# Multi-head masked graph attention with residual sum and layer normalization

A Trainium2 kernel in raw Bass, and a series of changes to it. Each change is traced through the code, then its result is given.

The kernel computes eight attention heads over 2048 nodes, adds their projected values to the input in `y_acc`, and applies a layer norm at the end. The first block projects the keys and values of head 0 while the vector engine builds mask tiles 0 to 3 from `adj` in four chunks each, and `sp` stores them in `m_dram`; the second block builds the other twelve tiles during head 0 and reloads masks through the four banks of `m_sb`. Each of the 128 steps handles one tile of 128 rows of one head: the tensor engine makes scores into PSUM banks, `score` adds the mask into `t_p`, the scalar engine takes the exponential, and transposed probabilities multiply the values. Matrix operands are split into a high and a low part, the high part by the scalar engine and the low part by the vector engine or GpSimd. Inside a block, order between engines and DMAs comes from explicit semaphores, among them `m_chunk` for finished mask chunks and `m_stored`, raised by 16 for each mask store.

## The inputs

The reference program's inputs, by name, type and shape:

~~~text
x: float32 [2048, 256]
adj: float32 [2048, 2048]
L0_gnn_Wq: float32 [256, 2048]
L0_gnn_Wk: float32 [256, 2048]
L0_gnn_Wv: float32 [256, 2048]
L0_gnn_Wout: float32 [2048, 256]
~~~

## The kernel

This version passes the check below.

~~~python
from contextlib import ExitStack
import concourse.bass as bass
from concourse import mybir
F32 = mybir.dt.float32
F32R = mybir.dt.float32r
ALU = mybir.AluOpType
ACT = mybir.ActivationFunctionType
AX_X = mybir.AxisListType.X
P = 128
BANK = 512
HI, LO = 0, 1
BIG = 2.0 ** 100
FLOOR = -1.0e6
NO_FLOOR = -(2.0 ** 120)
LOWEST = -3.0e38
EPS = 1e-5
def columns(w, c, size):
    return w.rearrange("(k p) n -> p k n", p=P)[:, :, bass.ds(c * size, size)]
def graph_attention_layernorm(nc, x, adj, wq, wk, wv, wout, out):
    N, D = x.shape
    H = wq.shape[1] // D
    C = N // (N // H)
    R = N // H
    KC = D // P
    HALVES = R // P
    TILES = C * HALVES
    BANKS = N // BANK
    TPB = BANK // P
    SCALE = float(D) ** -0.5
    assert C == H and KC == 2 and HALVES == 2 and BANKS == 4 and BANK == KC * R
    with ExitStack() as ctx:
        def sem(name):
            return ctx.enter_context(nc.semaphore(name))
        def sbuf(name, shape, dt=F32, where=ctx):
            return where.enter_context(nc.sbuf_tensor(name, shape, dt))
        m_dram = nc.dram_tensor("m_dram", [TILES, P, N], F32, kind="Internal").ap()
        y_acc = sbuf("y_acc", [P, TILES, D])
        ident = sbuf("ident", [P, P])
        k0 = sbuf("k0", [P, 2, KC, N], F32R)
        v0 = sbuf("v0", [P, TILES, 2, D], F32R)
        q_split = sbuf("q_split", [P, 2, KC, R], F32R)
        vt_split = sbuf("vt_split", [P, 2, KC, R], F32R)
        w_split = {n: sbuf(n, [P, 2, KC, D], F32R) for n in ("w_q", "w_k", "w_v")}
        before = ExitStack()
        raw_x, raw_wout = [], None
        for what in ("x0", "x1", "wout"):
            sbuf("high_of_" + what, [P, KC, D], where=before)
            raw_wout = sbuf("raw_" + what, [P, KC, D], where=before)
            raw_x.append(raw_wout)
        raw_x.pop()
        before.close()
        xt = [sbuf(f"xt{par}", [P, 2, KC, D], F32R) for par in range(2)]
        w_out = sbuf("w_out", [P, 2, KC, D], F32R)
        raw = {n: sbuf("raw_" + n, [P, KC, D]) for n in ("w_q", "w_k", "w_v")}
        m_sb = sbuf("m_sb", [P, BANKS, BANK])
        t_p = sbuf("t_p", [P, N])
        zero_mark = sbuf("zero_mark", [P, BANK], mybir.dt.uint8)
        small = sbuf("small", [P, 160])
        taken = [0]
        def part_of_small(n):
            taken[0] += n
            return small[:, taken[0] - n:taken[0]]
        bank_max = part_of_small(BANKS + 1)
        neg_max, row_sum, floor_exp, denom, rdenom = (part_of_small(1) for _ in range(5))
        chunk_count = part_of_small(BANKS)
        count = part_of_small(TILES)
        no_mask = part_of_small(TILES + 1)
        bn = part_of_small(6)
        mean_var = part_of_small(2 * TILES).rearrange("p (t s) -> p t s", s=2)
        var_eps, std, rstd, newton = (part_of_small(TILES) for _ in range(4))
        bank = [ctx.enter_context(nc.psum_tensor(f"bank{b}", [P, BANK], F32)) for b in range(8)]
        score_bank, pt_bank, y_bank, proj_bank = bank[0:4], bank[4:6], bank[6], bank[7]
        x_loaded, xt_turned, xt_hi, xt_lo = sem("x_loaded"), sem("xt_turned"), sem("xt_hi"), sem("xt_lo")
        wout_loaded, wout_hi, wout_lo = sem("wout_loaded"), sem("wout_hi"), sem("wout_lo")
        y_init = sem("y_init")
        m_loaded = [sem(f"m_loaded{b}") for b in range(BANKS)]
        q_done, k_done, vt_done, v_done = sem("q_done"), sem("k_done"), sem("vt_done"), sem("v_done")
        q_hi, k_hi, vt_hi, v_hi = sem("q_hi"), sem("k_hi"), sem("vt_hi"), sem("v_hi")
        q_lo, k_lo, vt_lo, v_lo = sem("q_lo"), sem("k_lo"), sem("vt_lo"), sem("v_lo")
        scores_done, scored = sem("scores_done"), sem("scored")
        w_hi = {n: sem("hi_" + n) for n in raw}
        w_lo = {n: sem("lo_" + n) for n in raw}
        raw_loaded = {n: sem("loaded_raw_" + n) for n in raw}
        adj_loaded = [sem(f"adj_loaded{i}") for i in range(BANKS)]
        marked, m_chunk, counted, m_stored = sem("marked"), sem("m_chunk"), sem("counted"), sem("m_stored")
        floor_copied, max_ready, exp_done, floor_done = (sem("floor_copied"), sem("max_ready"), sem("exp_done"),
                                                         sem("floor_done"))
        denom_ready, rdenom_ready = sem("denom_ready"), sem("rdenom_ready")
        floors_ready = sem("floors_ready")
        turned, pt_hi, pt_lo = sem("turned"), sem("pt_hi"), sem("pt_lo")
        y_done, y_half, y_added = sem("y_done"), sem("y_half"), sem("y_added")
        adj_rows = adj.rearrange("(f p c) j -> c f p j", f=HALVES, c=C)
        x_tokens = x.rearrange("(f p c) e -> f p c e", f=HALVES, c=C)
        out_tokens = out.rearrange("(f p c) e -> f p c e", f=HALVES, c=C)
        y_tokens = y_acc[:].rearrange("p (c f) e -> p f c e", f=HALVES)
        TERMS = [(a, b, k) for k in range(KC) for a, b in ((HI, HI), (HI, LO), (LO, HI))]
        def project(dst, left, right):
            for o in range(2):
                for i, (a, b, k) in enumerate(TERMS):
                    mm = nc.tensor.matmul(dst[:, o * R:(o + 1) * R], left[:, a, k, o * P:(o + 1) * P],
                                          right[:, b, k, :], start=(i == 0), stop=(i == len(TERMS) - 1))
            return mm
        def scores(k_both, f, b):
            for i, (a, kk, k) in enumerate(TERMS):
                mm = nc.tensor.matmul(score_bank[b][:], q_split[:, a, k, f * P:(f + 1) * P],
                                      k_both[:, kk, k, b * BANK:(b + 1) * BANK],
                                      start=(i == 0), stop=(i == len(TERMS) - 1))
            mm.then_inc(scores_done, 1)
        def turn_x(pe, par, bank_of_x, loads):
            pe.wait_ge(x_loaded, loads)
            for kc in range(KC):
                for f in range(HALVES):
                    mm = nc.tensor.transpose(bank_of_x[:, kc * R + f * P:kc * R + (f + 1) * P],
                                             raw_x[par][:, f, kc * P:(kc + 1) * P], ident[:])
            mm.then_inc(xt_turned, 1)
        def hi_of(act, done, value, dst, src, hi_sem, scale=1.0):
            act.wait_ge(done, value)
            nc.scalar.activation(dst, src, ACT.Copy, scale=scale).then_inc(hi_sem, 1)
        def exp_tile(act, value):
            act.wait_ge(max_ready, value)
            nc.scalar.activation(t_p[:], t_p[:], ACT.Exp, bias=neg_max, scale=1.0,
                                 accum_out=row_sum).then_inc(exp_done, 1)
            nc.scalar.activation(floor_exp, bank_max[:, BANKS:BANKS + 1], ACT.Exp, bias=neg_max,
                                 scale=1.0).then_inc(floor_done, 1)
        def hi_w(act, name, src, loads_sem, loads, used, uses):
            act.wait_ge(loads_sem, loads)
            if uses is not None:
                act.wait_ge(used, uses)
            nc.scalar.activation(w_split[name][:, HI], src, ACT.Copy).then_inc(w_hi[name], 1)
        def hi_wout(act, pieces):
            act.wait_ge(wout_loaded, pieces * 16)
            nc.scalar.activation(w_out[:, HI], raw_wout[:], ACT.Copy).then_inc(wout_hi, 1)
        def lo_w(pool, name, src, value):
            pool.wait_ge(w_hi[name], value)
            nc.gpsimd.tensor_tensor(w_split[name][:, LO], src, w_split[name][:, HI].bitcast(F32),
                                    ALU.subtract).then_inc(w_lo[name], 1)
        def lo_wout(pool, value):
            pool.wait_ge(wout_hi, value)
            nc.gpsimd.tensor_tensor(w_out[:, LO], raw_wout[:], w_out[:, HI].bitcast(F32),
                                    ALU.subtract).then_inc(wout_lo, 1)
        def lo_of(dve, hi_sem, value, dst, hi, src, lo_sem, scale=None):
            dve.wait_ge(hi_sem, value)
            if scale is None:
                ins = nc.vector.tensor_tensor(dst, src, hi.bitcast(F32), ALU.subtract)
            else:
                ins = nc.vector.scalar_tensor_tensor(out=dst, in0=src, scalar=scale, in1=hi.bitcast(F32),
                                                     op0=ALU.mult, op1=ALU.subtract)
            ins.then_inc(lo_sem, 1)
        def score(b, tile):
            if b == 0:
                nc.vector.tensor_scalar(bank_max[:, BANKS:BANKS + 1], no_mask[:, bass.ds(tile, 1)], FLOOR, None,
                                        ALU.add).then_inc(floor_copied, 1)
            nc.vector.tensor_tensor_reduce(out=t_p[:, b * BANK:(b + 1) * BANK], in0=score_bank[b][:],
                                           in1=m_sb[:, b, :], scale=2.0, scalar=LOWEST, op0=ALU.add,
                                           op1=ALU.max, accum_out=bank_max[:, b:b + 1]).then_inc(scored, 1)
        def row_max(dve, value, floors):
            dve.wait_ge(floor_copied, floors)
            dve.wait_ge(scored, value)
            nc.vector.tensor_reduce(neg_max, bank_max, AX_X, ALU.max, negate=True).then_inc(max_ready, 1)
        def build_chunk(dve, v, q):
            rows = BANK // C
            goal = m_sb[:].rearrange("p b k -> p (b k)") if isinstance(v, int) and v == 0 else m_build[:]
            s4 = v * BANKS if isinstance(v, int) else dve.snap(v * BANKS)
            dve.wait_ge(adj_loaded[q], v * 16 + 16)
            if not (isinstance(v, int) and v == 0 and q == 0):
                dve.wait_ge(m_chunk, s4 + q if q else s4)
            nc.vector.tensor_scalar(zero_mark[:], adj_chunk[q][:], 0.0, None, ALU.is_equal, ALU.add,
                                    accum_out=chunk_count[:, q:q + 1]).then_inc(marked, 1)
            dve.wait_ge(marked, s4 + (q + 1))
            if q == 0 and not (isinstance(v, int) and v <= 1):
                dve.wait_ge(m_stored, v * 16)
            nc.vector.scalar_tensor_tensor(
                out=goal.rearrange("p (c r) -> p c r", c=C)[:, :, q * rows:(q + 1) * rows],
                in0=zero_mark[:].rearrange("p (r c) -> p c r", c=C), scalar=-BIG,
                in1=adj_chunk[q][:].rearrange("p (r c) -> p c r", c=C),
                op0=ALU.mult, op1=ALU.add).then_inc(m_chunk, 1)
            if q == BANKS - 1:
                nc.vector.tensor_reduce(count[:, bass.ds(v, 1)], chunk_count, AX_X, ALU.add).then_inc(counted, 1)
                dve.wait_ge(counted, v + 1)
                nc.vector.tensor_scalar(no_mask[:, bass.ds(v, 1)], count[:, bass.ds(v, 1)], 0.0, NO_FLOOR,
                                        ALU.is_equal, ALU.mult).then_inc(floors_ready, 1)
        def k_part(k_both, part, c):
            return k_both[:, part, :, bass.ds(c * R, R)]
        def v_part(v_both, part, c):
            return v_both[:, bass.ds(c * HALVES, HALVES), part, :]
        def halves(bank_ap):
            return bank_ap[:].rearrange("p (o r) -> p o r", o=2)
        def rows_of(w, h):
            return w[bass.ds(h * R, R), :].rearrange("(a p) e -> p a e", p=P)
        def load_x(sp, par, h):
            sp.dma_start(raw_x[par][:], rows_of(x, h)).then_inc(x_loaded, 16)
        def load_wout(sp, h):
            sp.dma_start(raw_wout[:], rows_of(wout, h)).then_inc(wout_loaded, 16)
        def load_raw(sp, name, c):
            w = {"w_q": wq, "w_k": wk, "w_v": wv}[name]
            sp.dma_start(raw[name][:], columns(w, c, D)).then_inc(raw_loaded[name], 16)
        def load_adj(sp, q, c, f):
            sp.dma_start(adj_chunk[q][:], adj_rows[c, f][:, q * BANK:(q + 1) * BANK]).then_inc(adj_loaded[q], 16)
        def store_m(sp, tile):
            made = m_sb[:].rearrange("p b k -> p (b k)") if isinstance(tile, int) and tile == 0 else m_build[:]
            sp.dma_start(m_dram[tile], made).then_inc(m_stored, 16)
        def load_m(sp, b, tile):
            sp.dma_start(m_sb[:, b, :], m_dram[tile][:, b * BANK:(b + 1) * BANK]).then_inc(m_loaded[b], 16)
        early = ExitStack()
        places, adj_chunk = [], []
        def place():
            places.append(sbuf(f"place{len(places)}", [P, KC, D], where=early))
        for row in range(2 * KC):
            for _ in range(N // BANK - 1):
                place()
            adj_chunk.append(sbuf(f"adj_chunk{row}", [P, BANK], where=early))
        for _ in range(TILES - BANKS):
            place()
        m_build = sbuf("m_build", [P, N], where=early)
        early.close()
        k1 = sbuf("k1", [P, 2, KC, N], F32R)
        v1 = sbuf("v1", [P, TILES, 2, D], F32R)
        PT_SLOTS = 2
        pt = [sbuf(f"pt_{'hl'[part]}", [P, PT_SLOTS, BANK], F32R) for part in (HI, LO)]
        EARLY_TILES = 4
        early_w = {("w_v", c): places[2 * c] for c in range(C)}
        early_w.update({("w_k", c): places[2 * c + 1] for c in range(C)})
        early_w["w_q", 0] = places[2 * C]
        early_loaded = {key: sem("loaded_early_%s%d" % key) for key in early_w}
        ident_ready, ident_filled, no_mask_copied = sem("ident_ready"), sem("ident_filled"), sem("no_mask_copied")
        w_src = {"w_k": wk, "w_q": wq, "w_v": wv}
        k_bank, vt_banks, x_banks, v_bank = score_bank[0], pt_bank, score_bank[1:3], proj_bank
        with nc.Block() as block:
            @block.sync
            def _(sp):
                def load_early(name, c):
                    sp.dma_start(early_w[name, c][:], columns(w_src[name], c, D)).then_inc(early_loaded[name, c], 16)
                load_x(sp, 0, 0)
                load_early("w_v", 0)
                load_early("w_k", 0)
                load_wout(sp, 0)
                load_early("w_v", 1)
                for q in range(BANKS // 2):
                    load_adj(sp, q, 0, 0)
                load_early("w_k", 1)
                sp.wait_ge(x_loaded, 16)
                load_x(sp, 1, 1)
                for q in range(BANKS // 2, BANKS):
                    load_adj(sp, q, 0, 0)
                for c in range(2, C):
                    load_early("w_v", c)
                    load_early("w_k", c)
                load_early("w_q", 0)
                load_raw(sp, "w_q", 1)
                load_raw(sp, "w_k", 0)
                load_raw(sp, "w_v", 0)
                for t in range(EARLY_TILES):
                    for q in range(BANKS):
                        sp.wait_ge(m_chunk, t * BANKS + q + 1)
                        load_adj(sp, q, (t + 1) // 2, (t + 1) % 2)
                    store_m(sp, t)
                sp.wait_ge(v_done, C)
                load_wout(sp, 1)
                sp.wait_ge(m_stored, 16 * 2)
                for b in range(BANKS):
                    sp.wait_ge(scored, b + 1)
                    load_m(sp, b, 1)
                for f in range(HALVES):
                    sp.dma_start(y_tokens[:, f], x_tokens[f]).then_inc(y_init, 16)
            @block.gpsimd
            def _(pool):
                nc.gpsimd.memset(t_p[:, 0:P], 1.0).then_inc(ident_filled, 1)
                pool.wait_ge(ident_filled, 1)
                nc.gpsimd.affine_select(out=ident[:], in_=t_p[:, 0:P], compare_op=ALU.is_equal, fill=0.0, base=0,
                                        pattern=[[-1, P]], channel_multiplier=1).then_inc(ident_ready, 1)
                lo_w(pool, "w_v", early_w["w_v", 0][:], 1)
                lo_w(pool, "w_k", early_w["w_k", 0][:], 1)
                lo_w(pool, "w_v", early_w["w_v", 1][:], 2)
                lo_wout(pool, 1)
                for c in range(1, C):
                    lo_w(pool, "w_k", early_w["w_k", c][:], c + 1)
                    if c + 1 < C:
                        lo_w(pool, "w_v", early_w["w_v", c + 1][:], c + 2)
                lo_w(pool, "w_q", early_w["w_q", 0][:], 1)
            @block.scalar
            def _(act):
                def hi_early(name, c, used):
                    hi_w(act, name, early_w[name, c][:], early_loaded[name, c], 16, used, c if c else None)
                def hi_x(c):
                    hi_of(act, xt_turned, c + 1, xt[c][:, HI], halves(x_banks[c]), xt_hi)
                hi_x(0)
                hi_early("w_v", 0, vt_done)
                hi_early("w_k", 0, k_done)
                hi_early("w_v", 1, vt_done)
                hi_of(act, vt_done, 1, vt_split[:, HI], halves(vt_banks[0]), vt_hi)
                hi_wout(act, 1)
                for c in range(C):
                    hi_of(act, k_done, c + 1, k_part(k0, HI, c), halves(k_bank), k_hi)
                    if c + 1 < C:
                        hi_early("w_k", c + 1, k_done)
                    if c + 2 < C:
                        hi_early("w_v", c + 2, vt_done)
                    act.wait_ge(v_done, c + 1)
                    if c + 1 < C:
                        hi_of(act, vt_done, c + 2, vt_split[:, HI], halves(vt_banks[(c + 1) % 2]), vt_hi)
                    hi_of(act, v_done, c + 1, v_part(v0, HI, c), halves(v_bank), v_hi)
                    if c == 1:
                        hi_x(1)
                    if c == C - 2:
                        hi_early("w_q", 0, q_done)
                hi_of(act, q_done, 1, q_split[:, HI], halves(y_bank), q_hi, SCALE / 2)
                exp_tile(act, 1)
            @block.vector
            def _(dve):
                def lo_x(c):
                    lo_of(dve, xt_hi, c + 1, xt[c][:, LO], xt[c][:, HI], halves(x_banks[c]), xt_lo)
                lo_x(0)
                lo_of(dve, vt_hi, 1, vt_split[:, LO], vt_split[:, HI], halves(vt_banks[0]), vt_lo)
                for c in range(C):
                    lo_of(dve, k_hi, c + 1, k_part(k0, LO, c), k_part(k0, HI, c), halves(k_bank), k_lo)
                    build_chunk(dve, c // 2, 2 * (c % 2))
                    if c + 1 < C:
                        lo_of(dve, vt_hi, c + 2, vt_split[:, LO], vt_split[:, HI], halves(vt_banks[(c + 1) % 2]), vt_lo)
                    lo_of(dve, v_hi, c + 1, v_part(v0, LO, c), v_part(v0, HI, c), halves(v_bank), v_lo)
                    if c == 1:
                        lo_x(1)
                    if c == C - 1:
                        lo_of(dve, q_hi, 1, q_split[:, LO], q_split[:, HI], halves(y_bank), y_added, SCALE / 2)
                    build_chunk(dve, c // 2, 2 * (c % 2) + 1)
                nc.vector.tensor_copy(no_mask[:, TILES:TILES + 1], no_mask[:, 0:1]).then_inc(no_mask_copied, 1)
                for b in range(BANKS):
                    dve.wait_ge(scores_done, b + 1)
                    score(b, 0)
                row_max(dve, BANKS, 1)
            @block.tensor
            def _(pe):
                def early_vt(c):
                    pe.wait_ge(w_lo["w_v"], c + 1)
                    if c >= 2:
                        pe.wait_ge(vt_lo, c - 1)
                    project(vt_banks[c % 2], w_split["w_v"], xt[0]).then_inc(vt_done, 1)
                pe.wait_ge(ident_ready, 1)
                turn_x(pe, 0, x_banks[0], 16)
                pe.wait_ge(xt_lo, 1)
                early_vt(0)
                for c in range(C):
                    pe.wait_ge(w_lo["w_k"], c + 1)
                    if c >= 1:
                        pe.wait_ge(k_lo, c)
                    project(k_bank, w_split["w_k"], xt[0]).then_inc(k_done, 1)
                    if c + 1 < C:
                        early_vt(c + 1)
                    if c == 0:
                        pe.wait_ge(wout_lo, 1)
                    if c == C - 1:
                        pe.wait_ge(w_lo["w_q"], 1)
                        project(y_bank, w_split["w_q"], xt[0]).then_inc(q_done, 1)
                    pe.wait_ge(vt_lo, c + 1)
                    if c >= 1:
                        pe.wait_ge(v_lo, c)
                    project(v_bank, vt_split, w_out).then_inc(v_done, 1)
                    if c == 1:
                        turn_x(pe, 1, x_banks[1], 32)
                pe.wait_ge(k_lo, C)
                pe.wait_ge(xt_lo, 2)
                pe.wait_ge(y_added, 1)
                for b in range(BANKS):
                    scores(k0, 0, b)
        k_split, v_split = [k0, k1], [v0, v1]
        bn_ready, mv_ready, ln_var, ln_std = sem("bn_ready"), sem("mv_ready"), sem("ln_var"), sem("ln_std")
        ln_step, normed, stored = sem("ln_step"), sem("normed"), sem("stored")
        BUILD_BLOCKS = (TILES - EARLY_TILES) // HALVES
        def at(eng, value):
            return value if isinstance(value, int) else eng.snap(value)
        def heads(eng, block_steps, unroll_last=False):
            def one_head(par, h, has_next, more_x):
                block_steps(par, h, 0, has_next, more_x, False)
                with eng.Fori(1, C - 1) as c:
                    block_steps(par, h, c, has_next, more_x, False)
                block_steps(par, h, C - 1, has_next, more_x, False)
            block_steps(0, 0, 0, True, True, True)
            with eng.Fori(1, BUILD_BLOCKS) as c:
                block_steps(0, 0, c, True, True, True)
            for c in range(BUILD_BLOCKS, C):
                block_steps(0, 0, c, True, True, False)
            with eng.Fori(0, (H - 3) // 2) as pair:
                for par in (1, 0):
                    one_head(par, eng.snap(pair * 2 + (2 - par)), True, True)
            one_head(1, H - 3, True, True)
            one_head(0, H - 2, True, False)
            if unroll_last:
                for c in range(C):
                    block_steps(1, H - 1, c, False, False, False)
            else:
                one_head(1, H - 1, False, False)
        def place_of(eng, h, c):
            if isinstance(h, int):
                n = h * C + c if isinstance(c, int) else eng.snap(c + h * C)
            else:
                n = eng.snap(h * C + c)
            return n, isinstance(c, int) and c == 0, isinstance(c, int) and c == C - 1
        with nc.Block() as block:
            @block.sync
            def _(sp):
                def build_loads(c, f, more_adj):
                    v = c * 2 + (EARLY_TILES + f)
                    for q in range(BANKS):
                        sp.wait_ge(m_chunk, v * BANKS + (q + 1))
                        if more_adj or f == 0:
                            load_adj(sp, q, c + (EARLY_TILES // 2 + f), 1 - f)
                    sp.wait_ge(m_stored, v * 16)
                    store_m(sp, v)
                def block_steps(par, h, c, has_next, more_x, builds, more_adj=True):
                    n, opens, closes = place_of(sp, h, c)
                    s4 = at(sp, n * 8)
                    if isinstance(h, int) and h == 0 and isinstance(c, int) and c == C - 2:
                        sp.wait_ge(m_stored, 16 * TILES)
                    for f in range(HALVES):
                        if has_next or not closes:
                            first = at(sp, s4 + (4 * f + 5))
                            for b in range(BANKS):
                                sp.wait_ge(scored, first + b)
                                load_m(sp, b, f if closes else c * 2 + (f + 2))
                        if f == 0:
                            if has_next or not (isinstance(c, int) and c >= C - 2):
                                sp.wait_ge(w_lo["w_q"], n + 2)
                                load_raw(sp, "w_q", (c + 2) % C if isinstance(c, int) else c + 2)
                            if has_next and (more_x or not closes):
                                for name in ("w_k", "w_v"):
                                    sp.wait_ge(w_lo[name], n + (C + 1))
                                    load_raw(sp, name, (c + 1) % C if isinstance(c, int) else c + 1)
                            if more_x and isinstance(c, int) and c == C - 2:
                                sp.wait_ge(q_done, n + 2)
                                load_x(sp, par, h + 2)
                        if builds:
                            build_loads(c, f, more_adj)
                    if more_x and closes:
                        sp.wait_ge(v_done, n + (C + 1))
                        load_wout(sp, h + 2)
                def one_head(par, h, has_next, more_x):
                    with sp.Fori(0, C - 2) as c:
                        block_steps(par, h, c, has_next, more_x, False)
                    for c in range(C - 2, C):
                        block_steps(par, h, c, has_next, more_x, False)
                with sp.Fori(0, BUILD_BLOCKS - 1) as c:
                    block_steps(0, 0, c, True, True, True)
                block_steps(0, 0, BUILD_BLOCKS - 1, True, True, True, more_adj=False)
                for c in range(BUILD_BLOCKS, C):
                    block_steps(0, 0, c, True, True, False)
                with sp.Fori(0, (H - 3) // 2) as pair:
                    for par in (1, 0):
                        one_head(par, sp.snap(pair * 2 + (2 - par)), True, True)
                one_head(1, H - 3, True, True)
                one_head(0, H - 2, True, False)
                one_head(1, H - 1, False, False)
                for c in range(0, C, 2):
                    sp.wait_ge(normed, HALVES * (c + 2))
                    for f in range(HALVES):
                        sp.dma_start(out_tokens[f][:, c:c + 2], y_tokens[:, f, c:c + 2]).then_inc(stored, 16)
                sp.wait_ge(stored, 16 * TILES // 2)
            @block.tensor
            def _(pe):
                def turn(g):
                    for j in range(TPB):
                        mm = nc.tensor.transpose(pt_bank[g % 2][:, j * P:(j + 1) * P],
                                                 t_p[:, (TPB * g + j) * P:(TPB * g + j + 1) * P], ident[:])
                    mm.then_inc(turned, 1)
                def values(par, g, tiles=range(TPB)):
                    for j in tiles:
                        v = v_split[par][:, TPB * g + j]
                        hi_v = (y_bank[:], pt[HI][:, g % PT_SLOTS, j * P:(j + 1) * P], v.rearrange("p s d -> p (s d)"))
                        lo_v = (y_bank[:, 0:D], pt[LO][:, g % PT_SLOTS, j * P:(j + 1) * P], v[:, HI])
                        if g == 0 and j == 0:
                            nc.tensor.matmul(*hi_v, start=True, stop=False)
                            mm = nc.tensor.matmul(*lo_v, start=False, stop=False)
                        else:
                            nc.tensor.matmul(*lo_v, start=False, stop=False)
                            mm = nc.tensor.matmul(*hi_v, start=False, stop=(g == BANKS - 1 and j == TPB - 1))
                    return mm
                def step(par, f, h, n, has_next, more_x, opens, closes):
                    s4 = at(pe, n * 8 + 4 * f)
                    s1 = n * 2 + f
                    has_scores = has_next or not (closes and f == 1)
                    has_q = f == 0 and (has_next or not closes)
                    for g in range(BANKS):
                        if g == 0:
                            pe.wait_ge(exp_done, s1 + 1)
                        turn(g)
                        if has_scores:
                            if g == 0 and f == 1:
                                pe.wait_ge(q_lo, n + 1)
                                if closes:
                                    pe.wait_ge(k_lo, n + (C + 1))
                            pe.wait_ge(scored, s4 + (g + 1))
                            scores(k_split[1 - par if closes and f == 1 else par], 1 - f, g)
                        if g == 1:
                            pe.wait_ge(pt_lo, s4 + 1)
                            pe.wait_ge(y_added, s1 + 1)
                            if f == 0:
                                pe.wait_ge(v_lo, n + C if has_next else H * C)
                            if f == 0 and closes and more_x:
                                turn_x(pe, par, proj_bank, h * 16 + 48)
                            values(par, 0)
                            if has_next and f == 1:
                                pe.wait_ge(w_lo["w_v"], n + (C + 1))
                                pe.wait_ge(k_lo, n + (C + 1))
                                project(proj_bank, w_split["w_v"], xt[1 - par]).then_inc(vt_done, 1)
                        if g == 2:
                            pe.wait_ge(pt_lo, s4 + 2)
                            values(par, 1)
                    if has_q:
                        pe.wait_ge(w_lo["w_q"], n + 2)
                        if closes and more_x:
                            pe.wait_ge(xt_lo, h + 3)
                        if not has_next:
                            pe.wait_ge(q_lo, n)
                        project(proj_bank, w_split["w_q"], xt[1 - par if closes else par]).then_inc(q_done, 1)
                    pe.wait_ge(pt_lo, s4 + 3)
                    values(par, 2)
                    if f == 0:
                        pe.wait_ge(pt_lo, s4 + 4)
                        values(par, 3, range(TPB // 2))
                    if has_next and f == 0:
                        pe.wait_ge(w_lo["w_k"], n + (C + 1))
                        pe.wait_ge(q_lo, n + 1)
                        project(proj_bank, w_split["w_k"], xt[1 - par]).then_inc(k_done, 1)
                    if has_next and f == 1:
                        pe.wait_ge(vt_lo, n + (C + 1))
                        if opens:
                            pe.wait_ge(wout_lo, h + 2)
                        project(proj_bank, vt_split, w_out).then_inc(v_done, 1)
                    if f == 1:
                        pe.wait_ge(pt_lo, s4 + 4)
                    values(par, 3, range(TPB // 2 if f == 0 else 0, TPB)).then_inc(y_done, 1)
                def block_steps(par, h, c, has_next, more_x, builds):
                    n, opens, closes = place_of(pe, h, c)
                    for f in range(HALVES):
                        step(par, f, h, n, has_next, more_x, opens, closes)
                heads(pe, block_steps)
            @block.gpsimd
            def _(pool):
                def block_steps(par, h, c, has_next, more_x, builds):
                    n, opens, closes = place_of(pool, h, c)
                    if has_next or not closes:
                        lo_w(pool, "w_q", raw["w_q"][:], n + 2)
                    if has_next:
                        lo_w(pool, "w_k", raw["w_k"][:], n + (C + 1))
                        lo_w(pool, "w_v", raw["w_v"][:], n + (C + 1))
                    if has_next and opens:
                        lo_wout(pool, h + 2)
                heads(pool, block_steps)
            @block.scalar
            def _(act):
                def block_steps(par, h, c, has_next, more_x, builds):
                    n, opens, closes = place_of(act, h, c)
                    def hi_next(name, used, uses):
                        hi_w(act, name, raw[name][:], raw_loaded[name], n * 16 + 16, used, uses)
                    for f in range(HALVES):
                        s4 = at(act, n * 8 + 4 * f)
                        for g in range(BANKS):
                            hi_of(act, turned, s4 + (g + 1), pt[HI][:, g % PT_SLOTS, :], pt_bank[g % 2][:], pt_hi)
                            if f == 0:
                                if g == 0 and (has_next or not closes):
                                    hi_next("w_q", q_done, n + 1)
                                if g == 1 and has_next:
                                    hi_next("w_k", k_done, n + C)
                                if g == 2 and has_next:
                                    hi_next("w_v", vt_done, n + C)
                                if g == 1 and closes and more_x:
                                    hi_of(act, xt_turned, h + 3, xt[par][:, HI], halves(proj_bank), xt_hi)
                                if g == 3 and opens and has_next:
                                    hi_wout(act, h + 2)
                            if g == 1 and f == 1 and has_next:
                                hi_of(act, vt_done, n + (C + 1), vt_split[:, HI], halves(proj_bank), vt_hi)
                        if f == 0 and (has_next or not closes):
                            hi_of(act, q_done, n + 2, q_split[:, HI], halves(proj_bank), q_hi, SCALE / 2)
                        if has_next or not (closes and f == 1):
                            exp_tile(act, n * 2 + (f + 2))
                        if has_next and f == 0:
                            hi_of(act, k_done, n + (C + 1), k_part(k_split[1 - par], HI, c), halves(proj_bank), k_hi)
                        if has_next and f == 1:
                            hi_of(act, v_done, n + (C + 1), v_part(v_split[1 - par], HI, c), halves(proj_bank), v_hi)
                heads(act, block_steps)
                act.wait_ge(ln_var, 1)
                nc.scalar.activation(std, var_eps, ACT.Sqrt).then_inc(ln_std, 1)
            @block.vector
            def _(dve):
                def step(par, f, h, n, c, has_next, more_x, builds, opens, closes):
                    s4 = at(dve, n * 8 + 4 * f)
                    s1 = at(dve, n * 2 + f)
                    has_scores = has_next or not (closes and f == 1)
                    for g in range(BANKS):
                        if has_scores:
                            dve.wait_ge(scores_done, s4 + (5 + g))
                            dve.wait_ge(m_loaded[g], s1 * 16 + 16)
                        lo_of(dve, pt_hi, s4 + (g + 1), pt[LO][:, g % PT_SLOTS, :], pt[HI][:, g % PT_SLOTS, :],
                              pt_bank[g % 2][:], pt_lo)
                        if has_scores:
                            score(g, c * HALVES + (f + 1))
                        if g == 0:
                            dve.wait_ge(exp_done, s1 + 1)
                            dve.wait_ge(floor_done, s1 + 1)
                            nc.vector.scalar_tensor_tensor(out=denom, in0=floor_exp,
                                                           scalar=count[:, bass.ds(c * HALVES + f, 1)], in1=row_sum,
                                                           op0=ALU.mult, op1=ALU.add).then_inc(denom_ready, 1)
                            dve.wait_ge(denom_ready, s1 + 1)
                            nc.vector.reciprocal(rdenom, denom).then_inc(rdenom_ready, 1)
                        if builds and g == 2:
                            v = dve.snap(c * HALVES + (f + EARLY_TILES))
                            build_chunk(dve, v, 0)
                        if g == 1 and f == 0 and closes and more_x:
                            lo_of(dve, xt_hi, h + 3, xt[par][:, LO], xt[par][:, HI], halves(proj_bank), xt_lo)
                        if g == 1 and f == 1 and has_next:
                            lo_of(dve, vt_hi, n + (C + 1), vt_split[:, LO], vt_split[:, HI],
                                  halves(proj_bank), vt_lo)
                    if has_scores:
                        row_max(dve, s4 + 8, s1 + 2)
                    if f == 0 and (has_next or not closes):
                        lo_of(dve, q_hi, n + 2, q_split[:, LO], q_split[:, HI], halves(proj_bank), q_lo, SCALE / 2)
                    if builds:
                        build_chunk(dve, v, 1)
                        build_chunk(dve, v, 2)
                    if has_next and f == 0:
                        lo_of(dve, k_hi, n + (C + 1), k_part(k_split[1 - par], LO, c), k_part(k_split[1 - par], HI, c),
                              halves(proj_bank), k_lo)
                    if has_next and f == 1:
                        lo_of(dve, v_hi, n + (C + 1), v_part(v_split[1 - par], LO, c), v_part(v_split[1 - par], HI, c),
                              halves(proj_bank), v_lo)
                    if builds:
                        build_chunk(dve, v, 3)
                    tile = c * HALVES + f
                    y = y_acc[:, tile, :] if isinstance(tile, int) else \
                        y_acc[:, bass.ds(tile, 1), :].rearrange("p a d -> p (a d)")
                    if isinstance(h, int) and h == 0 and opens:
                        dve.wait_ge(y_init, 32)
                    dve.wait_ge(y_done, s1 + 1)
                    dve.wait_ge(rdenom_ready, s1 + 1)
                    nc.vector.scalar_tensor_tensor(out=y, in0=y_bank[:, 0:D], scalar=rdenom, in1=y,
                                                   op0=ALU.mult, op1=ALU.add).then_inc(y_half, 1)
                    dve.wait_ge(y_half, s1 + 1)
                    nc.vector.scalar_tensor_tensor(out=y, in0=y_bank[:, D:2 * D], scalar=rdenom, in1=y,
                                                   op0=ALU.mult, op1=ALU.add).then_inc(y_added, 1)
                    if not has_next:
                        dve.wait_ge(y_added, s1 + 2)
                        nc.vector.bn_stats(bn, y).then_inc(bn_ready, 1)
                        tile = c * HALVES + f
                        dve.wait_ge(bn_ready, tile + 1)
                        nc.vector.bn_aggr(mean_var[:, tile, :], bn).then_inc(mv_ready, 1)
                def block_steps(par, h, c, has_next, more_x, builds):
                    n, opens, closes = place_of(dve, h, c)
                    for f in range(HALVES):
                        step(par, f, h, n, c, has_next, more_x, builds, opens, closes)
                heads(dve, block_steps, unroll_last=True)
                dve.wait_ge(mv_ready, TILES)
                nc.vector.tensor_scalar(var_eps, mean_var[:, :, 1], EPS, None, ALU.add).then_inc(ln_var, 1)
                dve.wait_ge(ln_std, 1)
                nc.vector.reciprocal(rstd, std).then_inc(ln_step, 1)
                dve.wait_ge(ln_step, 1)
                nc.vector.tensor_tensor(newton, rstd, rstd, ALU.mult).then_inc(ln_step, 1)
                dve.wait_ge(ln_step, 2)
                nc.vector.tensor_tensor(std, newton, var_eps, ALU.mult).then_inc(ln_step, 1)
                dve.wait_ge(ln_step, 3)
                nc.vector.tensor_scalar(newton, std, -0.5, 1.5, ALU.mult, ALU.add).then_inc(ln_step, 1)
                dve.wait_ge(ln_step, 4)
                nc.vector.tensor_tensor(var_eps, newton, rstd, ALU.mult).then_inc(ln_step, 1)
                dve.wait_ge(ln_step, 5)
                inv = var_eps
                for t in range(TILES):
                    nc.vector.tensor_scalar(y_acc[:, t, :], y_acc[:, t, :], mean_var[:, t, 0:1], inv[:, t:t + 1],
                                            ALU.subtract, ALU.mult).then_inc(normed, 1)
_INS = ["x", "adj", "L0_gnn_Wq", "L0_gnn_Wk", "L0_gnn_Wv", "L0_gnn_Wout"]
def kernel(**inputs):
    import numpy as _np
    import concourse.bacc as _bacc
    from concourse.bass_utils import run_bass_kernel_spmd as _run
    nc = _bacc.Bacc("TRN2", target_bir_lowering=False, num_devices=1)
    arrays, args = {}, []
    for name in _INS:
        a = _np.ascontiguousarray(inputs[name])
        arrays[f"in_{name}_dram"] = a
        args.append(nc.dram_tensor(f"in_{name}_dram", a.shape, mybir.dt.from_np(a.dtype), kind="ExternalInput").ap())
    args.append(nc.dram_tensor("out_0_dram", inputs["x"].shape, F32, kind="ExternalOutput").ap())
    graph_attention_layernorm(nc, *args)
    r = _run(nc, [arrays], core_ids=[0])
    return r.results[0]["out_0_dram"]
~~~

## The check

Each version is built for the chip and then run in the instruction-level simulator with its race detector on. The run must end, and the outputs must be finite and agree with the reference within bounds. A version can fail by a data race (a PSUM bank conflict among them), a semaphore race, a deadlock, NaN or inf, wrong values, a read of memory that it has not written, or a refusal by the build. The simulator fills memory that was never written with NaN and refuses most reads of bytes that still belong to an earlier tile.

## Change 1, to the kernel above

~~~diff
--- before.py
+++ after.py
@@ -157,9 +157,11 @@
             dve.wait_ge(floor_copied, floors)
             dve.wait_ge(scored, value)
             nc.vector.tensor_reduce(neg_max, bank_max, AX_X, ALU.max, negate=True).then_inc(max_ready, 1)
+        def m_made(v):
+            first = {0: m_sb[:].rearrange("p b k -> p (b k)"), 2: t_p[:]}
+            return first.get(v, m_build[:]) if isinstance(v, int) else m_build[:]
         def build_chunk(dve, v, q):
             rows = BANK // C
-            goal = m_sb[:].rearrange("p b k -> p (b k)") if isinstance(v, int) and v == 0 else m_build[:]
             s4 = v * BANKS if isinstance(v, int) else dve.snap(v * BANKS)
             dve.wait_ge(adj_loaded[q], v * 16 + 16)
             if not (isinstance(v, int) and v == 0 and q == 0):
@@ -167,10 +169,12 @@
             nc.vector.tensor_scalar(zero_mark[:], adj_chunk[q][:], 0.0, None, ALU.is_equal, ALU.add,
                                     accum_out=chunk_count[:, q:q + 1]).then_inc(marked, 1)
             dve.wait_ge(marked, s4 + (q + 1))
-            if q == 0 and not (isinstance(v, int) and v <= 1):
+            if q == 0 and isinstance(v, int) and v == 3:
+                dve.wait_ge(m_stored, 16 * 2)
+            if q == 0 and not (isinstance(v, int) and v <= 3):
                 dve.wait_ge(m_stored, v * 16)
             nc.vector.scalar_tensor_tensor(
-                out=goal.rearrange("p (c r) -> p c r", c=C)[:, :, q * rows:(q + 1) * rows],
+                out=m_made(v).rearrange("p (c r) -> p c r", c=C)[:, :, q * rows:(q + 1) * rows],
                 in0=zero_mark[:].rearrange("p (r c) -> p c r", c=C), scalar=-BIG,
                 in1=adj_chunk[q][:].rearrange("p (r c) -> p c r", c=C),
                 op0=ALU.mult, op1=ALU.add).then_inc(m_chunk, 1)
@@ -197,8 +201,7 @@
         def load_adj(sp, q, c, f):
             sp.dma_start(adj_chunk[q][:], adj_rows[c, f][:, q * BANK:(q + 1) * BANK]).then_inc(adj_loaded[q], 16)
         def store_m(sp, tile):
-            made = m_sb[:].rearrange("p b k -> p (b k)") if isinstance(tile, int) and tile == 0 else m_build[:]
-            sp.dma_start(m_dram[tile], made).then_inc(m_stored, 16)
+            sp.dma_start(m_dram[tile], m_made(tile)).then_inc(m_stored, 16)
         def load_m(sp, b, tile):
             sp.dma_start(m_sb[:, b, :], m_dram[tile][:, b * BANK:(b + 1) * BANK]).then_inc(m_loaded[b], 16)
         early = ExitStack()
@@ -323,6 +326,7 @@
                         lo_of(dve, q_hi, 1, q_split[:, LO], q_split[:, HI], halves(y_bank), y_added, SCALE / 2)
                     build_chunk(dve, c // 2, 2 * (c % 2) + 1)
                 nc.vector.tensor_copy(no_mask[:, TILES:TILES + 1], no_mask[:, 0:1]).then_inc(no_mask_copied, 1)
+                dve.wait_ge(m_stored, 16 * 3)
                 for b in range(BANKS):
                     dve.wait_ge(scores_done, b + 1)
                     score(b, 0)
~~~

The change builds mask tile 2 in `t_p` instead of `m_build`, holds tile 3's build until `m_stored` reaches 32, and holds the first `score` until it reaches 48. Two things are to be checked: whether each `m_stored` threshold proves that the particular store it guards has finished reading its buffer, and whether `t_p` holds no other live data while tile 2 occupies it.

`sp` calls `store_m` for tiles 0 to 3 after `m_chunk` reaches 4, 8, 12 and 16, and each store adds 16 to `m_stored`. Tile 2's build, exempted by `v <= 3`, no longer waits for 32, so no line proves one of these four stores complete before the next of them is issued. The Trainium skill, page "DMA: Bandwidth & Descriptors", states that a wait on a semaphore shared by DMAs in flight can be filled by a later DMA's engine completions.

`dve.wait_ge(m_stored, 16 * 3)` follows tile 3's last chunk, which releases tile 3's store. Tiles 0, 1 and 3 can supply the 48 while tile 2's store is pending. Only three tiny instructions separate `m_chunk` 16 from the 48, so tile 3's store can still be in flight there.

`t_p` earlier held only the identity seed, consumed before `ident_ready`. Next `score` overwrites `t_p` without proof that tile 2's store has read it.

Verdict: it fails with a semaphore race.

Result: the version failed with a semaphore race.

~~~text
SemaphoreRace: SP (I-115) increments semaphore 142:m_stored from 48 to 64 and is not ordered after DVE (I-437)'s wait for it >= 48, which can be met by SP (I-106) (incremented it to 48) and also by this update: on hardware the wait may pass after either.
~~~

## Change 2, to the kernel above

~~~diff
--- before.py
+++ after.py
@@ -67,7 +67,7 @@
         no_mask = part_of_small(TILES + 1)
         bn = part_of_small(6)
         mean_var = part_of_small(2 * TILES).rearrange("p (t s) -> p t s", s=2)
-        var_eps, std, rstd, newton = (part_of_small(TILES) for _ in range(4))
+        var_eps, std, rstd, newton = (m_sb[:, 0, i * TILES:(i + 1) * TILES] for i in range(4))
         bank = [ctx.enter_context(nc.psum_tensor(f"bank{b}", [P, BANK], F32)) for b in range(8)]
         score_bank, pt_bank, y_bank, proj_bank = bank[0:4], bank[4:6], bank[6], bank[7]
         x_loaded, xt_turned, xt_hi, xt_lo = sem("x_loaded"), sem("xt_turned"), sem("xt_hi"), sem("xt_lo")
@@ -83,6 +83,7 @@
         raw_loaded = {n: sem("loaded_raw_" + n) for n in raw}
         adj_loaded = [sem(f"adj_loaded{i}") for i in range(BANKS)]
         marked, m_chunk, counted, m_stored = sem("marked"), sem("m_chunk"), sem("counted"), sem("m_stored")
+        summed = sem("summed")
         floor_copied, max_ready, exp_done, floor_done = (sem("floor_copied"), sem("max_ready"), sem("exp_done"),
                                                          sem("floor_done"))
         denom_ready, rdenom_ready = sem("denom_ready"), sem("rdenom_ready")
~~~

The change places `var_eps`, `std`, `rstd` and `newton` in the first columns of `m_sb` bank 0 instead of `small`, and declares a semaphore `summed`. Two things are to be checked: whether the four slices are disjoint and have the shape their readers take, and whether the last `load_m` into that bank and the last `score` reading it precede the first write of `var_eps`.

`m_sb` is `[P, BANKS, BANK]`, so the four slices are `[P, 16]` fp32 views at columns 0–15, 16–31, 32–47 and 48–63 of bank 0. They are disjoint and have the shape that `part_of_small(TILES)` gave, and `inv[:, t:t + 1]` is still one column. `summed` brings the named semaphores to 84, against the 256 on the core (Trainium skill, page "Trainium Kernel Development and Optimization"), of which some are reserved, and no line uses it.

Bank 0 gets one `load_m` in the first block and one in each of the 128 steps except the last two: 127 loads, or 2032. The last `score(g, ...)` on that bank, at `c` 7 and `f` 0 of the last head, has `s1` 126 and waits for 126 × 16 + 16 = 2032. No load is outstanding after it.

`score` is called 4 + 4 × 127 = 512 times. `row_max(dve, s4 + 8, s1 + 2)` with `s4` 504 waits for `scored` at 512, and the vector queue writes `var_eps` only later, after `mv_ready` at 16. Every read of the mask has ended by then.

Verdict: it passes the check.

Result: the version passed the check.

## Change 3, to the kernel above

~~~diff
--- before.py
+++ after.py
@@ -157,9 +157,11 @@
             dve.wait_ge(floor_copied, floors)
             dve.wait_ge(scored, value)
             nc.vector.tensor_reduce(neg_max, bank_max, AX_X, ALU.max, negate=True).then_inc(max_ready, 1)
+        def m_made(v):
+            first = {0: m_sb[:].rearrange("p b k -> p (b k)"), 2: t_p[:]}
+            return first.get(v, m_build[:]) if isinstance(v, int) else m_build[:]
         def build_chunk(dve, v, q):
             rows = BANK // C
-            goal = m_sb[:].rearrange("p b k -> p (b k)") if isinstance(v, int) and v == 0 else m_build[:]
             s4 = v * BANKS if isinstance(v, int) else dve.snap(v * BANKS)
             dve.wait_ge(adj_loaded[q], v * 16 + 16)
             if not (isinstance(v, int) and v == 0 and q == 0):
@@ -167,10 +169,12 @@
             nc.vector.tensor_scalar(zero_mark[:], adj_chunk[q][:], 0.0, None, ALU.is_equal, ALU.add,
                                     accum_out=chunk_count[:, q:q + 1]).then_inc(marked, 1)
             dve.wait_ge(marked, s4 + (q + 1))
-            if q == 0 and not (isinstance(v, int) and v <= 1):
+            if q == 0 and isinstance(v, int) and v == 3:
+                dve.wait_ge(m_stored, 16 * 2)
+            if q == 0 and not (isinstance(v, int) and v <= 3):
                 dve.wait_ge(m_stored, v * 16)
             nc.vector.scalar_tensor_tensor(
-                out=goal.rearrange("p (c r) -> p c r", c=C)[:, :, q * rows:(q + 1) * rows],
+                out=m_made(v).rearrange("p (c r) -> p c r", c=C)[:, :, q * rows:(q + 1) * rows],
                 in0=zero_mark[:].rearrange("p (r c) -> p c r", c=C), scalar=-BIG,
                 in1=adj_chunk[q][:].rearrange("p (r c) -> p c r", c=C),
                 op0=ALU.mult, op1=ALU.add).then_inc(m_chunk, 1)
@@ -197,8 +201,7 @@
         def load_adj(sp, q, c, f):
             sp.dma_start(adj_chunk[q][:], adj_rows[c, f][:, q * BANK:(q + 1) * BANK]).then_inc(adj_loaded[q], 16)
         def store_m(sp, tile):
-            made = m_sb[:].rearrange("p b k -> p (b k)") if isinstance(tile, int) and tile == 0 else m_build[:]
-            sp.dma_start(m_dram[tile], made).then_inc(m_stored, 16)
+            sp.dma_start(m_dram[tile], m_made(tile)).then_inc(m_stored, 16)
         def load_m(sp, b, tile):
             sp.dma_start(m_sb[:, b, :], m_dram[tile][:, b * BANK:(b + 1) * BANK]).then_inc(m_loaded[b], 16)
         early = ExitStack()
@@ -253,6 +256,8 @@
                     for q in range(BANKS):
                         sp.wait_ge(m_chunk, t * BANKS + q + 1)
                         load_adj(sp, q, (t + 1) // 2, (t + 1) % 2)
+                    if t:
+                        sp.wait_ge(m_stored, 16 * t)
                     store_m(sp, t)
                 sp.wait_ge(v_done, C)
                 load_wout(sp, 1)
@@ -323,6 +328,7 @@
                         lo_of(dve, q_hi, 1, q_split[:, LO], q_split[:, HI], halves(y_bank), y_added, SCALE / 2)
                     build_chunk(dve, c // 2, 2 * (c % 2) + 1)
                 nc.vector.tensor_copy(no_mask[:, TILES:TILES + 1], no_mask[:, 0:1]).then_inc(no_mask_copied, 1)
+                dve.wait_ge(m_stored, 16 * 3)
                 for b in range(BANKS):
                     dve.wait_ge(scores_done, b + 1)
                     score(b, 0)
~~~

The change builds and stores mask tile 2 through `t_p`, makes `sp` wait for the earlier stores before each early `store_m`, and adds `m_stored` waits before tile 3's build and the first `score`. Two things are to be checked: whether `t_p` is free from tile 2's first chunk until its store ends, and whether `m_stored` at 32 means tile 1's store has finished reading `m_build`.

Before tile 2, only `pool` touches `t_p`: a memset of `t_p[:, 0:P]` and the `affine_select` that reads it and raises `ident_ready`. The first transposes wait for that, and their `xt_turned` leads through `xt_hi` to `lo_x(0)` on the vector queue, ahead of every `build_chunk`. Tile 2's four chunks of 8 × 64 columns fill the 2048 columns. The next writer is `score(0, 0)`, behind `dve.wait_ge(m_stored, 16 * 3)`.

Each store adds 16, and `sp` issues tiles 1, 2 and 3 only at 16, 32 and 48. Until 48 is reached only tiles 0, 1 and 2 have been issued, so 48 needs every increment of all three. `t_p` is therefore free of its store before `score` writes it.

By the same count, 32 needs both of the first two stores in full. Tile 1's read of `m_build` has ended when tile 3's chunk writes there. The new `sp` waits concern stores already issued, and tile 3's `load_adj` calls precede the wait at `t` 2, so no circle forms.

Verdict: it passes the check.

Result: the version passed the check.

## Change 4, on top of change 3

~~~diff
--- before.py
+++ after.py
@@ -328,7 +328,6 @@
                         lo_of(dve, q_hi, 1, q_split[:, LO], q_split[:, HI], halves(y_bank), y_added, SCALE / 2)
                     build_chunk(dve, c // 2, 2 * (c % 2) + 1)
                 nc.vector.tensor_copy(no_mask[:, TILES:TILES + 1], no_mask[:, 0:1]).then_inc(no_mask_copied, 1)
-                dve.wait_ge(m_stored, 16 * 3)
                 for b in range(BANKS):
                     dve.wait_ge(scores_done, b + 1)
                     score(b, 0)
~~~

The change removes the vector engine's wait for `m_stored` to reach 48 before the first four calls of `score`. Two things are to be checked: whether the remaining waits order tile 2's store out of `t_p` before `score` writes `t_p`, and whether the waits on `sp` still complete that store before `load_m` reads `m_dram[2]`.

In the version it starts from, tile 2 is built in `t_p`, and `store_m(sp, 2)` reads all 2048 columns of it. `sp` issues that store after `m_chunk` 12 and `m_stored` 32, and its completion raises the count to 48. The only `m_stored` wait left on the vector queue in this block is `dve.wait_ge(m_stored, 16 * 2)`, and 32 is the count at which the store starts. The `score` calls wait for `scores_done`. Behind it, `scores(k0, 0, b)` waits for `k_lo`, `xt_lo` and `y_added`, which the vector engine raises without waiting for that store. Tile 3's `adj_loaded` waits concern loads issued before the store. Nothing keeps `score(0, 0)` from writing `t_p[:, 0:512]` while the store is reading it.

On `sp`, `sp.wait_ge(m_stored, 16 * t)` at `t` 3 requires 48 before the last early store. `load_m` of tile 2 comes later on that queue, in the second block, so the store has landed by then. That place holds, but what landed can contain scores in place of mask values.

Verdict: it fails with a data race.

Result: the version failed with a data race.

~~~text
RaceCondition: Single-core race (core 0)
WRITE(t_p) without proper synchronization with prior op READ(t_p) that updates m_stored to 48, but this WRITE only waited on m_stored >= 32. The prior op is SDMA packets on HWDGE queue of SP (qSPDynamicHW) engines 0,1,2,3,4,5,6,7,8,9,10,11,12,13,14,15 (#41 on engine 0).
Prior Instruction I-108 :  SP DMACopy wait:S[m_stored]>=32 out=[dt.float32@m_dram_set+524288:[[2048, 128], [1, 2048]]] in=[dt.float32@t_p_set:[[2048, 128], [1, 2048]]] queue=qSPDynamicHW mode=Copy oob_is_err=True cce_op=AluOpType.bypass single_packet=False ant_dge_precooked=True  update:S[m_stored]+=16
[cut]
~~~

## Change 5, on top of change 3

~~~diff
--- before.py
+++ after.py
@@ -201,7 +201,8 @@
         def load_adj(sp, q, c, f):
             sp.dma_start(adj_chunk[q][:], adj_rows[c, f][:, q * BANK:(q + 1) * BANK]).then_inc(adj_loaded[q], 16)
         def store_m(sp, tile):
-            sp.dma_start(m_dram[tile], m_made(tile)).then_inc(m_stored, 16)
+            made = m_sb[:].rearrange("p b k -> p (b k)") if isinstance(tile, int) and tile == 0 else m_build[:]
+            sp.dma_start(m_dram[tile], made).then_inc(m_stored, 16)
         def load_m(sp, b, tile):
             sp.dma_start(m_sb[:, b, :], m_dram[tile][:, b * BANK:(b + 1) * BANK]).then_inc(m_loaded[b], 16)
         early = ExitStack()
~~~

The change makes `store_m` choose its source itself, `m_sb` for tile 0 and `m_build` for every other tile, while `build_chunk` still takes its destination from `m_made`. Two things are to be checked: whether `m_build` stays unwritten while any store reads it, and whether for every tile the buffer `store_m` reads is the one `build_chunk` filled.

In the version it starts from, tile 1's store is the only early store out of `m_build` before tile 3 overwrites it. Now `store_m(sp, 2)` reads `m_build` too. `sp` issues it after `m_chunk` 12 and `sp.wait_ge(m_stored, 16 * t)`, which is 32, and its completion raises the count to 48. `m_made(3)` returns `m_build`, and the only `m_stored` wait in tile 3's first chunk is `dve.wait_ge(m_stored, 16 * 2)`; the `v * 16` wait exempts `v <= 3`. The store's start and the chunk's write share the condition 32, and neither waits for the other. The chunk's 8 × 64 columns can land in `m_build` while the store reads them.

Tiles 0, 1 and 3 are built and stored in the same buffer: `m_sb`, `m_build`, `m_build`. Tile 2 is filled in `t_p` but stored from `m_build`, which holds tile 1's mask. This second fault puts a wrong mask in `m_dram[2]`, yet it is first used by a `load_m` in the second block. The unordered write comes earlier, in the first block.

Verdict: it fails with a data race.

Result: the version failed with a data race.

~~~text
RaceCondition: Single-core race (core 0)
WRITE(m_build) without proper synchronization with prior op READ(m_build) that updates m_stored to 48, but this WRITE only waited on m_stored >= 32. The prior op is SDMA packets on HWDGE queue of SP (qSPDynamicHW) engines 0,1,2,3,4,5,6,7,8,9,10,11,12,13,14,15 (#41 on engine 0).
Prior Instruction I-108 :  SP DMACopy wait:S[m_stored]>=32 out=[dt.float32@m_dram_set+524288:[[2048, 128], [1, 2048]]] in=[dt.float32@m_build_set:[[2048, 128], [1, 2048]]] queue=qSPDynamicHW mode=Copy oob_is_err=True cce_op=AluOpType.bypass single_packet=False ant_dge_precooked=True  update:S[m_stored]+=16
[cut]
~~~
